# A change to a kernel

A Trainium2 kernel in raw Bass. Each change is traced through the code before it is run; then its result is given, and at the end why.

## The inputs

The reference program's inputs, by name, type and shape:

~~~text
x: float32 [16, 128, 128]
ctx_1024: float32 [16, 77, 128]
g_xattn: float32 [1]
g_ffn: float32 [1]
L0_xattn_Wq: float32 [128, 128]
L0_xattn_Wk: float32 [128, 128]
L0_xattn_Wv: float32 [128, 128]
L0_xattn_gru_wih: float32 [384, 128]
L0_xattn_gru_whh: float32 [384, 128]
L0_xattn_gru_bih: float32 [384]
L0_xattn_gru_bhh: float32 [384]
L0_xattn_slot_norm_w: float32 [128]
L0_xattn_input_norm_w: float32 [128]
L0_ffn_Wg: float32 [128, 8]
L0_ffn_W_in: float32 [8, 128, 512]
L0_ffn_W_out: float32 [8, 256, 128]
~~~

## The kernel

This version passes the check below. Parts that the changes do not touch are left out, as marked.

~~~python
from contextlib import ExitStack
import concourse.bass as bass
from concourse import mybir
F32 = mybir.dt.float32
F32R = mybir.dt.float32r
BF16 = mybir.dt.bfloat16
I32 = mybir.dt.int32
ALU = mybir.AluOpType
ACT = mybir.ActivationFunctionType
AX = mybir.AxisListType
P = 128
D = 128
K = 128
NUM_ITERS = 3
LN_EPS = 1e-5
RMS_EPS = 1e-6
ATTN_EPS = 1e-6
SCALE = D ** -0.5
GB = 4
GN = GB * K
TOPK = 2
def flamingo_block(nc, x, ctx_in, g_xattn, g_ffn, Wq, Wk, Wv, wih, whh, bih, bhh, slot_w, input_w, Wg, W_in, W_out,
                   out):
    B, _, _ = x.shape
    M = ctx_in.shape[1]
    E = Wg.shape[1]
    F = W_out.shape[1]
    G = B // GB
    NS = G * NUM_ITERS
    CAP = -(-TOPK * B * K * 5 // (4 * E))
    CH = CAP // P
    WIN = 2 * CAP
    PAY = 8
    ROW = D + PAY
    TOK1, PR, RK, EX1 = D, D + 1, D + 3, D + 5
    T = B * K
    FC = F // P
    NA = 3
    HALF = [(0, NA), (NA, CH)]
    NCT = [6, 5, 5]
    CT0 = [0, 6, 11]
    FAR = 1.0e5
    assert CAP % P == 0 and K == P and D == P and sum(NCT) == B
    with ExitStack() as st:
        def sb(name, shape, dt=F32):
            return st.enter_context(nc.sbuf_tensor(name, shape, dt))
        def sem(name):
            return st.enter_context(nc.semaphore(name))
        shares = nc.dram_tensor("shares", [TOPK * T, D], F32, kind="Internal").ap()
        windows = nc.dram_tensor("windows", [E * WIN, ROW], F32, kind="Internal").ap()
# ... lines 51 to 81 left out
        score_w = sb("score_w", [P, B, M + E])
# ... lines 83 to 94 left out
        slots0 = sb("slots0", [P, B, D])
        slotsT = sb("slotsT", [P, B, K])
        rstd = sb("rstd", [P, B])
        ssum = sb("ssum", [P, GB])
# ... lines 99 to 113 left out
        narg = sb("narg", [P, GN])
        cand = sb("cand", [P, GN])
        diff = sb("diff", [P, GN])
        gdiff = sb("gdiff", [P, GN])
        x1 = sb("x1", [P, B, D])
# ... lines 119 to 127 left out
        oh = sb("oh", [P, 2, GB, TOPK, E], BF16)
        osum = sb("osum", [P, TOPK * E])
        before = sb("before", [P, G + 1, TOPK * E], BF16)
        earg = sb("earg", [P, GB, E])
        ex = sb("ex", [P, GB, E])
        pz = sb("pz", [P, GB])
        pinv = sb("pinv", [P, GB])
        nmr = sb("nmr", [P, B])
        nw_i = sb("nw_i", [P, GB], I32)
        nw_y = sb("nw_y", [P, GB])
        nw_t = sb("nw_t", [P, GB])
        prod = sb("prod", [P, GB, TOPK, E])
        brow = sb("brow", [P, GB, TOPK])
        far = sb("far", [P, GB, TOPK])
        dest_f = sb("dest_f", [P, GB, TOPK])
        dest = sb("dest", [P, B, TOPK], I32)
        cnt = sb("cnt", [P, E])
        start_f = sb("start_f", [P, E])
        start = sb("start", [P, E], I32)
        win = sb("win", [P, 2, CH, ROW])
        winT = sb("winT", [P, 2, CAP])
        act_a = sb("act_a", [P, 2, NA * P])
        hid = sb("hid", [P, 2, FC, CAP])
        y = sb("y", [P, 2, CH, D])
        m_eq = sb("m_eq", [P, CH, E])
        m_t = sb("m_t", [P, CH])
        m_i = sb("m_i", [P, CH])
        m_d = sb("m_d", [P, CH])
        m_p = sb("m_p", [P, CH, TOPK])
        m_n = sb("m_n", [P, CH])
        m_a = sb("m_a", [P, CH])
        m_b = sb("m_b", [P, CH])
        m_g = sb("m_g", [P, 2, CH])
        m_z = sb("m_z", [P, CH])
        idx = sb("idx", [P, 2, CH], I32)
        bank = [st.enter_context(nc.psum_tensor(f"bank{i}", [P, 512], F32)) for i in range(8)]
        score_ps, turn_ps = bank[0], bank[1]
        hr_ps, hz_ps, hn_ps, xn_ps = bank[4:8]
        def rank_ps(g):
            return bank[3 if g else 0][:, 0:GB * TOPK * E]
        def upd_ps(j):
            return bank[2 + j // 2][:, (j % 2) * 256:(j % 2) * 256 + D + 1]
        names = ("ld_rows ld_wqk ld_wv ld_whh ld_wih ld_wg ld_g consts ident_ok pre_mm pre_act pre_dve cols_ok "
                 "csq_ok csum_ok cms_ok rstdc_ok st0_ok mv0_ok ve0_ok rs0_ok sq0_ok sqe_ok rstd_ready slots0_ok "
                 "hcols_ok biases_ok tg_ok vones_ok "
                 "upd_done upd_out updT_done updT_out state_turned stats_sum sms_ready scores_done scores_out "
                 "scoresT_done nmaxraw_ok nmax_ready exp_done zinv_ok probs_ready asum_ok ainv_ok hn_done hn_out "
                 "r_gate z_gate n_gate r_done z_done rhn_ok narg_ready cand_ready diff_ok gdiff_ok state_ready "
                 "x1_ready st1_ok mv1_ok ve1_ok rs1_ok rows_ready lg_done logit_ok centre_ok wgc_ok std0_ok xw_ok nmr_ok ft earg_ok ex_ok "
                 "oh_ok before_ok rank_out rank_done dest_ok cnt_done start_ok zeroed prefilled scattered "
                 "win_read0 win_read1 winT_done winT_out unit_done gelu_done hid_done outA_done outB_done "
                 "moe idx_ok gate_ok y_ready shared0 shared1 sum_ok out_ready stored ld_win0 ld_win1 ld_wout0 ld_wout1 gate_step w_hi_ok upd_lo_ok hi_ok split_ok").split()
        S = {n: sem(n) for n in names}
        ld_share = [sem(f"ld_share{g}") for g in range(G)]
        ld_ctx = [sem(f"ld_ctx{c}") for c in range(3)]
        ld_x = [sem(f"ld_x{g}") for g in range(G)]
        block = st.enter_context(nc.Block())
        jobs = [("ctxT", 0, 1, "act"), ("params", 0, 0, "dve"), ("slots0T", 0, 4, "act"), ("score_w", 0, 5, "dve"),
                ("ctxT", 1, 2, "act"), ("ctxT", 2, 3, "act"), ("router", 0, 6, "dve"), ("v", 0, 7, "dve"),
                ("slots0T", 1, 4, "act"), ("whhT", 0, 5, "dve"), ("wihT", 0, 6, "dve"), ("v", 1, 2, "dve"),
                ("score_w", 1, 3, "dve"), ("slots0T", 2, 4, "act"), ("v", 2, 7, "dve"), ("score_w", 2, 5, "dve"),
                ("v", 3, 6, "dve"), ("slots0T", 3, 4, "act")]
        FIRST = 7
        def taken(i):
            return S["pre_" + jobs[i][3]], sum(j[3] == jobs[i][3] for j in jobs[:i + 1])
        def job(what, part):
            return [j[:2] for j in jobs].index((what, part))
        UNITS = 2 * FC
        LINKS = 9
        def later(e, first=2):
            return not isinstance(e, int) or e >= first
        def load_shares(eng, g):
            for k, dst in enumerate((slots0, x_tok)):
                r0 = k * T + g * GN
                eng.dma_start(dst[:, g * GB:(g + 1) * GB, :], shares[r0:r0 + GN, :].rearrange("(b p) d -> p b d", p=P))\
                    .then_inc(ld_share[g], 16)
        def store_out(eng, g):
            eng.wait_ge(S["out_ready"], g + 1)
            eng.dma_start(out[g * GB:(g + 1) * GB].rearrange("b p d -> p b d"),
                          x1[:, g * GB:(g + 1) * GB, :]).then_inc(S["stored"], 16)
        @block.sync
        def _(sp):
            def load_ctx(c):
                c0, n = CT0[c], NCT[c]
                sp.dma_start(ctx_tok[:, c0:c0 + n, :], ctx_in[c0:c0 + n].rearrange("b m d -> m b d"))\
                    .then_inc(ld_ctx[c], 16)
# ... lines 214 to 239 left out
            def read_window(e, h):
                first = sp.value_load(start[0:1, e:e + 1] if isinstance(e, int) else start[0:1, bass.ds(e, 1)],
                                      min_val=0, max_val=E * WIN - CAP)
                if later(e):
                    sp.wait_ge(S["winT_done"], e - 1)
                    sp.wait_ge(S["gate_ok"], e - 1)
                sp.dma_start(win[:, h].rearrange("p c r -> p (c r)"),
                             windows[bass.ds(first, CAP), :].rearrange("(p c) r -> p (c r)", c=CH))\
                    .then_inc(S[f"win_read{h}"], 16)
            def load_weights(e0, h, units0):
                e = e0 + h
                sp.wait_ge(S["unit_done"], units0 + (h - 1) * UNITS)
                sp.dma_start(win_w[:, h, :], W_in[bass.ds(e, 1)].rearrange("a d f -> d (a f)"))\
                    .then_inc(S[f"ld_win{h}"], 16)
                sp.wait_ge(S["outB_done"], e - 1)
                sp.dma_start(wout_w[:, h], W_out[bass.ds(e, 1)].rearrange("a (c p) h -> p (a c) h", p=P))\
                    .then_inc(S[f"ld_wout{h}"], 16)
# ... lines 257 to 272 left out
        def _(pool):
# ... lines 274 to 285 left out
            pool.iota(eid[:], [[1, E]], base=0, channel_multiplier=0,
                      allow_small_or_imprecise_dtypes=True).then_inc(S["consts"], 1)
            pool.iota(first_row[:], [[WIN, E]], base=CAP, channel_multiplier=0,
                      allow_small_or_imprecise_dtypes=True).then_inc(S["consts"], 1)
            pool.memset(e_now[:], 0.0).then_inc(S["consts"], 1)
            pool.iota(rows_sb[:, :, TOK1], [[P, B]], base=1, channel_multiplier=1,
                      allow_small_or_imprecise_dtypes=True).then_inc(S["consts"], 1)
            def power(dst, src, n, done):
                pool.tensor_tensor(dst, src, neg_half[0:dst.shape[0], 0:n], ALU.pow).then_inc(done, 1)
            def rstd_x(g):
                pool.wait_ge(S["ve0_ok"], g + 1)
                power(rs0[:, g * GB:(g + 1) * GB], ve0[:, g * GB:(g + 1) * GB], GB, S["rs0_ok"])
            def rstd_slots(g):
                pool.wait_ge(S["sqe_ok"], g + 1)
                power(rstd[:, g * GB:(g + 1) * GB], sq0[:, g * GB:(g + 1) * GB], GB, S["rstd_ready"])
            def rstd_ctx(g):
                c = slice(g * GB, (g + 1) * GB)
                pool.wait_ge(S["csum_ok"], g + 1)
                pool.tensor_scalar(cms[:, c], csum[:, c], 1.0 / D, RMS_EPS, ALU.mult, ALU.add)\
                    .then_inc(S["cms_ok"], 1)
                pool.wait_ge(S["cms_ok"], g + 1)
                power(rstd_c[:, c], cms[:, c], GB, S["rstdc_ok"])
            def split_state(g, before):
                state, hi, lo = (t[:, g * GB:(g + 1) * GB, :].rearrange("p b k -> p (b k)")
                                 for t in (slotsT, state_hi, state_lo))
                pool.tensor_tensor(hi, state, zeros[:, 0:GN], ALU.add).then_inc(S["hi_ok"], 1)
                pool.wait_ge(S["hi_ok"], before + 1)
                pool.tensor_tensor(lo, state, hi, ALU.subtract).then_inc(S["split_ok"], 1)
            def split_first(g):
                pool.wait_ge(*taken(job("slots0T", g)))
                split_state(g, g)
            rstd_x(0)
            rstd_slots(0)
            rstd_x(1)
            rstd_ctx(0)
            rstd_slots(1)
            rstd_x(2)
            rstd_ctx(1)
            rstd_x(3)
            rstd_slots(2)
            split_first(0)
            rstd_ctx(2)
            rstd_slots(3)
            rstd_ctx(3)
            for g in range(1, G):
                split_first(g)
            def step(s, g):
                c = slice((g - 2) % G * GB, (g - 2) % G * GB + GB)
                pool.wait_ge(S["sms_ready"], s - 1)
                power(rstd[:, c], sms[:], GB, S["rstd_ready"])
                pool.wait_ge(S["state_ready"], s - 1)
                split_state((g - 2) % G, s + (G - 2))
            with pool.Fori(2, NS - 2, G) as s0:
                for k in range(G):
                    step(s0 + k, (k + 2) % G)
            for g in range(2):
                pool.wait_ge(S["ve1_ok"], g + 1)
                power(rs1[:, g * GB:(g + 1) * GB], ve1[:, g, :], GB, S["rs1_ok"])
            def place(g):
                pool.wait_ge(S["dest_ok"], g + 1)
                if g == 0:
                    pool.wait_ge(S["zeroed"], 16 * E)
                for b in range(g * GB, (g + 1) * GB):
                    for k in range(TOPK):
                        pool.indirect_dma_start(windows, bass.IndirectOffsetOnAxis(dest[:, b, k:k + 1], 0),
                                                rows_sb[:, b, :], None, bounds_check=E * WIN - 1,
                                                oob_is_err=False).then_inc(S["scattered"], 16)
            for g in range(G):
                place(g)
            pool.wait_ge(S["prefilled"], 16 * TOPK * G)
            for e in range(E):
                for half, (c0, c1) in enumerate(HALF):
                    pool.wait_ge(S["y_ready"], 2 * e + half + 1)
                    for c in range(c0, c1):
                        pool.indirect_dma_start(shares, bass.IndirectOffsetOnAxis(idx[:, e % 2, c:c + 1], 0),
                                                y[:, e % 2, c, :], None, bounds_check=TOPK * T - 1,
                                                oob_is_err=False).then_inc(S[f"shared{e % 2}"], 16)
        @block.scalar
        def _(act):
            def load_x(g):
                act.dma_start(x_tok[:, g * GB:(g + 1) * GB, :],
                              x[g * GB:(g + 1) * GB].rearrange("b p d -> p b d")).then_inc(ld_x[g], 16)
            load_x(0)
            for i, v in enumerate((bih, bhh)):
                act.dma_start(prow[3 * i:3 * i + 3, :], v.rearrange("(c p) -> c p", p=D)).then_inc(S["ld_rows"], 16)
            for g in range(1, G):
                load_x(g)
            act.wait_ge(S["consts"], 1)
            nc.scalar.activation(tg[:, 0:1], neg_half[:, 0:1], ACT.Exp).then_inc(S["tg_ok"], 1)
            def context_squares(g):
                for b in range(g * GB, (g + 1) * GB):
                    act.wait_ge(ld_ctx[0 if b < CT0[1] else 1 if b < CT0[2] else 2], 16)
                    last = nc.scalar.activation(csq[:, b, :], ctx_tok[:, b, :], ACT.Square,
                                                accum_out=csum[:, b:b + 1])
                last.then_inc(S["csum_ok"], 1)
            def take(i):
                what, part, bk, who = jobs[i]
                act.wait_ge(S["pre_mm"], i + 1)
                if what == "ctxT":
                    b0, n = CT0[part], NCT[part]
                    src, dst = bank[bk][:, 0:n * M], ctxT[:, b0:b0 + n, :].rearrange("p b m -> p (b m)")
                elif what == "slots0T":
                    src = bank[bk][:]
                    dst = slotsT[:, part * GB:(part + 1) * GB, :].rearrange("p b k -> p (b k)")
                else:
                    src, hi = bank[bk][:, 0:3 * D], {"whhT": whh_hi, "wihT": wih_hi}[what]
                    nc.scalar.activation(hi[:].rearrange("p c d -> p (c d)"), src, ACT.Copy)\
                        .then_inc(S["w_hi_ok"], 1)
                    return
                nc.scalar.activation(dst, src, ACT.Copy).then_inc(S["pre_act"], 1)
            context_squares(0)
# ... lines 397 to 412 left out
            def stats(s):
                act.wait_ge(S["state_turned"], s - 1)
                act.wait_ge(S["sms_ready"], s - 2)
                for j in range(GB):
                    last = nc.scalar.activation(sjunk[:, j, :], turn_ps[:, j * D:(j + 1) * D], ACT.Square,
                                                accum_out=ssum[:, j:j + 1])
                last.then_inc(S["stats_sum"], 1)
            def candidate(s):
                act.wait_ge(S["narg_ready"], s + 1)
                if not isinstance(s, int) or s >= 1:
                    act.wait_ge(S["state_ready"], s)
                nc.scalar.activation(cand[:], narg[:], ACT.Tanh, bias=cols[:, 2:3]).then_inc(S["cand_ready"], 1)
            def step(s, g, with_stats=True, with_next=True, then=None):
                if with_stats:
                    stats(s)
                if not isinstance(s, int) or s >= 1:
                    candidate(s - 1)
                act.wait_ge(S["updT_done"], s + 1)
                if not isinstance(s, int) or s >= 1:
                    act.wait_ge(S["n_gate"], s)
                nc.scalar.activation(upd_hi[:], bank[2][:], ACT.Copy).then_inc(S["updT_out"], 1)
                if then is not None:
                    rows(then)
                    route_exp(then)
                if with_next:
                    exps(s + 1, (g + 1) % G)
                act.wait_ge(S["hn_done"], s + 1)
                if not isinstance(s, int) or s >= 1:
                    act.wait_ge(S["rhn_ok"], s)
                nc.scalar.activation(hnb[:], hn_ps[:], ACT.Identity, bias=hcols[:, 5:6], scale=0.5)\
                    .then_inc(S["hn_out"], 1)
                act.wait_ge(S["r_gate"], s + 1)
                nc.scalar.activation(tr[:], hr_ps[:], ACT.Tanh, bias=rzb[:, 0:1], scale=0.5).then_inc(S["r_done"], 1)
                act.wait_ge(S["z_gate"], s + 1)
                if not isinstance(s, int) or s >= 1:
                    act.wait_ge(S["gdiff_ok"], s)
                nc.scalar.activation(tz[:], hz_ps[:], ACT.Tanh, bias=rzb[:, 1:2], scale=0.5).then_inc(S["z_done"], 1)
            def rows(g):
                act.wait_ge(S["nmr_ok"], g + 1)
                for b in range(g * GB, (g + 1) * GB):
                    last = nc.scalar.activation(rows_sb[:, b, 0:D], x1[:, b, :], ACT.Identity,
                                                bias=nmr[:, b:b + 1], scale=rs1[:, b:b + 1])
                last.then_inc(S["rows_ready"], 1)
            def route_exp(g):
                act.wait_ge(S["earg_ok"], g + 1)
                act.wait_ge(S["rs1_ok"], g + 1)
                for j in range(GB):
                    last = nc.scalar.activation(ex[:, j, :], earg[:, j, :], ACT.Exp,
                                                scale=rs1[:, g * GB + j:g * GB + j + 1], accum_out=pz[:, j:j + 1])
                last.then_inc(S["ex_ok"], 1)
# ... lines 463 to 472 left out
            for s in range(2):
                step(s, s, with_stats=False)
            with act.Fori(2, NS - 2, G) as s0:
                for k in range(G):
                    step(s0 + k, (k + 2) % G)
            step(NS - 2, 2, with_stats=False)
            step(NS - 1, 3, with_stats=False, with_next=False, then=0)
            candidate(NS - 1)
            rows(1)
            route_exp(1)
# ... lines 483 to 485 left out
            def turn_out(e, h):
                act.wait_ge(S["winT_done"], e + 1)
                if later(e):
                    act.wait_ge(S["unit_done"], (e - 1) * UNITS)
                nc.scalar.activation(winT[:, h, 0:4 * P], bank[4][:], ACT.Copy)
                nc.scalar.activation(winT[:, h, 4 * P:CAP], bank[5][:, 0:CAP - 4 * P], ACT.Copy)\
                    .then_inc(S["winT_out"], 1)
            def expert(e0, h, units0, last=False):
                for u in range(UNITS):
                    half = u // FC
# ... lines 496 to 520 left out
        def _(pe):
            def prepare(i):
                what, part, bk, who = jobs[i]
                for k in range(i):
                    if jobs[k][2] == bk:
                        pe.wait_ge(*taken(k))
                if what == "params":
                    pe.wait_ge(S["ld_rows"], 64)
                    nc.tensor.transpose(bank[bk][:, 0:8], prow[:], ident[0:8, 0:8])
                    pe.wait_ge(S["ld_wqk"], 32)
                    nc.tensor.matmul(bank[bk][:, 256:384], wk_sb[:], wq_sb[:], start=True, stop=True)
                    pe.wait_ge(S["ld_wv"], 16)
                    last = nc.tensor.transpose(bank[bk][:, 128:256], wv_sb[:], ident[:])
                elif what == "ctxT":
                    pe.wait_ge(S["ident_ok"], 2)
                    pe.wait_ge(ld_ctx[part], 16)
                    for n in range(NCT[part]):
                        last = nc.tensor.transpose(bank[bk][:, n * M:(n + 1) * M], ctx_tok[:, CT0[part] + n, :],
                                                   ident[0:M, 0:M])
                elif what == "slots0T":
                    pe.wait_ge(S["slots0_ok"], part + 1)
                    for j in range(GB):
                        last = nc.tensor.transpose(bank[bk][:, j * K:(j + 1) * K], slots0[:, part * GB + j, :],
                                                   ident[:])
                elif what == "router":
                    pe.wait_ge(S["ld_wg"], 16)
                    pe.wait_ge(S["centre_ok"], 1)
                    last = nc.tensor.matmul(bank[bk][:, 0:E], centre[:], wg_sb[:], start=True, stop=True)
                elif what == "score_w":
                    pe.wait_ge(*taken(job("params", 0)))
                    pe.wait_ge(*taken(job("ctxT", part)))
                    b0, n = CT0[part], NCT[part]
                    last = nc.tensor.matmul(bank[bk][:, 0:n * M], mT[:],
                                            ctxT[:, b0:b0 + n, :].rearrange("p b m -> p (b m)"),
                                            start=True, stop=True)
                elif what == "v":
                    pe.wait_ge(*taken(job("params", 0)))
                    last_b = part * GB + GB - 1
                    pe.wait_ge(*taken(job("ctxT", 0 if last_b < CT0[1] else 1 if last_b < CT0[2] else 2)))
                    for j in range(GB):
                        last = nc.tensor.matmul(bank[bk][0:M, j * D:(j + 1) * D], ctxT[:, part * GB + j, :], wvT[:],
                                                start=True, stop=True)
                else:
                    pe.wait_ge(S["ld_" + what[:3]], 16)
                    w = {"whhT": whh_sb, "wihT": wih_sb}[what]
                    for c in range(3):
                        last = nc.tensor.transpose(bank[bk][:, c * D:(c + 1) * D], w[:, c, :], ident[:])
                last.then_inc(S["pre_mm"], 1)
            def score(s, g):
                if not isinstance(s, int) or s >= 1:
                    pe.wait_ge(S["scores_out"], s)
                if not isinstance(s, int) or s >= G:
                    pe.wait_ge(S["state_ready"], s - G + 1)
                for j in range(GB):
                    b = g * GB + j
                    last = nc.tensor.matmul(score_ps[:, j * (M + E):(j + 1) * (M + E)], slotsT[:, b, :], score_w[:, b, :],
                                            start=True, stop=True)
                last.then_inc(S["scores_done"], 1)
            def turn_scores(s, stats_before):
                pe.wait_ge(S["scores_out"], s + 1)
                if stats_before is not None:
                    pe.wait_ge(*stats_before)
                for j in range(GB):
                    last = nc.tensor.transpose(turn_ps[0:M, j * K:(j + 1) * K], scores[:, j, :], ident[:])
                last.then_inc(S["scoresT_done"], 1)
            def turn_state(s, g):
                pe.wait_ge(S["state_ready"], s + 1)
                for j in range(GB):
                    last = nc.tensor.transpose(turn_ps[:, j * D:(j + 1) * D], slotsT[:, g * GB + j, :], ident[:])
                last.then_inc(S["state_turned"], 1)
            def update(s, g):
                pe.wait_ge(S["probs_ready"], s + 1)
                if not isinstance(s, int) or s >= 1:
                    pe.wait_ge(S["upd_lo_ok"], s)
                for j in range(GB):
                    last = nc.tensor.matmul(upd_ps(j), probs[:, g % 2, j, :], v_one[:, g * GB + j, :],
                                            start=True, stop=True)
                last.then_inc(S["upd_done"], 1)
            def turn_update(s):
                pe.wait_ge(S["upd_out"], s + 1)
                for j in range(GB):
                    last = nc.tensor.transpose(bank[2][:, j * K:(j + 1) * K], upd[:, j, :], ident[:])
                last.then_inc(S["updT_done"], 1)
            def product(out, w_hi, w_lo, x_hi, x_lo, start, stop):
                nc.tensor.matmul(out, w_hi, x_hi, start=start, stop=False)
                nc.tensor.matmul(out, w_hi, x_lo, start=False, stop=False)
                return nc.tensor.matmul(out, w_lo, x_hi, start=False, stop=stop)
            def of_state(out, c, g, stop):
                hi, lo = (t[:, g * GB:(g + 1) * GB, :].rearrange("p b k -> p (b k)") for t in (state_hi, state_lo))
                return product(out[:], whh_hi[:, c, :], whh_lo[:, c, :], hi, lo, True, stop)
            def of_update(out, c, start):
                return product(out[:], wih_hi[:, c, :], wih_lo[:, c, :], upd_hi[:], upd_lo[:], start, True)
            def gate_hn(s, g):
                pe.wait_ge(S["split_ok"], s + 1)
                if not isinstance(s, int) or s >= 1:
                    pe.wait_ge(S["hn_out"], s)
                of_state(hn_ps, 2, g, True).then_inc(S["hn_done"], 1)
            def gates_h(s, g):
                if not isinstance(s, int) or s >= 1:
                    pe.wait_ge(S["r_done"], s)
                of_state(hr_ps, 0, g, False)
                if not isinstance(s, int) or s >= 1:
                    pe.wait_ge(S["z_done"], s)
                of_state(hz_ps, 1, g, False)
            def gates_x(s):
                pe.wait_ge(S["upd_lo_ok"], s + 1)
                of_update(hr_ps, 0, False).then_inc(S["r_gate"], 1)
                of_update(hz_ps, 1, False).then_inc(S["z_gate"], 1)
                if not isinstance(s, int) or s >= 1:
                    pe.wait_ge(S["narg_ready"], s)
                of_update(xn_ps, 2, True).then_inc(S["n_gate"], 1)
            def logits(g):
                pe.wait_ge(S["state_ready"], NS - G + g + 1)
                pe.wait_ge(S["scores_out"], NS)
                if g:
                    pe.wait_ge(S["logit_ok"], g)
                    pe.wait_ge(S["rank_out"], 1)
                for j in range(GB):
                    last = nc.tensor.matmul(bank[0][:, 384 + j * E:384 + (j + 1) * E], slotsT[:, g * GB + j, :],
                                            score_w[:, 0, M:M + E], start=True, stop=True)
                last.then_inc(S["lg_done"], 1)
            def ranks(g):
                W = TOPK * E
                o = rank_ps(g)
                now = oh[:, g % 2].rearrange("p t k e -> p (t k e)")
                pe.wait_ge(S["before_ok"], g + 1)
                if g:
                    pe.wait_ge(S["rank_out"], g)
                pe.wait_ge(S["oh_ok"], g + 1)
                nc.tensor.matmul(o, ones_b[:], before[:, g, :].unsqueeze(1).to_broadcast([P, GB, W]),
                                 start=True, stop=False)
                for j in range(1, GB):
                    for k in range(j, GB):
                        nc.tensor.matmul(o[:, k * W:(k + 1) * W], ones_b[:], now[:, (j - 1) * W:j * W],
                                         start=False, stop=False, skip_group_check=True)
                nc.tensor.matmul(o, tri[:], now, start=False, stop=True).then_inc(S["rank_done"], 1)
            for i in range(FIRST):
                prepare(i)
            pe.wait_ge(*taken(job("slots0T", 0)))
            pe.wait_ge(*taken(job("router", 0)))
            score(0, 0)
            for i in range(FIRST, FIRST + 3):
                prepare(i)
            turn_scores(0, None)
            for i in range(FIRST + 3, len(jobs)):
                prepare(i)
            pe.wait_ge(*taken(len(jobs) - 1))
            pe.wait_ge(*taken(job("v", 3)))
            def step(s, g, stats_before):
                if not isinstance(s, int) or s >= 2:
                    pe.wait_ge(S["exp_done"], s + 1)
                    turn_state(s - 2, (g - 2) % G)
                score(s + 1, (g + 1) % G)
                update(s, g)
                turn_scores(s + 1, stats_before)
                gate_hn(s, g)
                turn_update(s)
                gates_h(s, g)
                gates_x(s)
            for s in range(2):
                step(s, s, None)
            with pe.Fori(2, NS - 2, G) as s0:
                for k in range(G):
                    step(s0 + k, (k + 2) % G, (S["stats_sum"], s0 + (k - 1)))
            step(NS - 2, 2, (S["x1_ready"], 1))
            logits(0)
            ranks(0)
            s, g = NS - 1, 3
            pe.wait_ge(S["exp_done"], NS)
            turn_state(s - 2, 1)
            update(s, g)
            gate_hn(s, g)
            turn_update(s)
            gates_h(s, g)
            gates_x(s)
            logits(1)
            ranks(1)
            pe.wait_ge(S["x1_ready"], 2)
            turn_state(NS - 2, 2)
            logits(2)
            ranks(2)
            pe.wait_ge(S["x1_ready"], 3)
            turn_state(NS - 1, 3)
            logits(3)
            ranks(3)
            pe.wait_ge(S["before_ok"], G + 1)
            nc.tensor.matmul(bank[7][:, 0:E], ones_b[:], before[:, G, 0:E], start=True, stop=True)\
                .then_inc(S["cnt_done"], 1)
            def turn_window(e, h, dmas):
                pe.wait_ge(S[f"win_read{h}"], dmas)
                if later(e, 1):
                    pe.wait_ge(S["winT_out"], e)
                for c in range(CH):
                    o = bank[4][:, c * P:(c + 1) * P] if c < 4 else bank[5][:, 0:P]
                    last = nc.tensor.transpose(o, win[:, h, c, 0:D], ident[:])
                last.then_inc(S["winT_done"], 1)
            def unit(e, h, units0, dma0, half, f):
                u = half * FC + f
                q = units0 + (h * UNITS + u)
                c0, c1 = HALF[half][0] * P, HALF[half][1] * P
                if later(q):
                    pe.wait_ge(S["hid_done"], q - 1)
                if u == 0:
                    pe.wait_ge(S[f"ld_win{h}"], dma0 + 16)
                    pe.wait_ge(S["winT_out"], e + 1)
                for k in range(2):
                    last = nc.tensor.matmul(bank[2 * (u % 2) + k][:, 0:c1 - c0],
                                            win_w[:, h, k * F + f * P:k * F + (f + 1) * P],
                                            winT[:, h, c0:c1], start=True, stop=True)
                last.then_inc(S["unit_done"], 1)
            def down(e, h, units0, dma0, half):
                if half == 0:
                    pe.wait_ge(S[f"ld_wout{h}"], dma0 + 16)
                pe.wait_ge(S["hid_done"], units0 + (h * UNITS + (half + 1) * FC))
                for c in range(*HALF[half]):
                    for f in range(FC):
                        last = nc.tensor.matmul(bank[6 + half][:, (c - HALF[half][0]) * D:(c - HALF[half][0] + 1) * D],
                                                hid[:, h, f, c * P:(c + 1) * P], wout_w[:, h, f, :],
                                                start=(f == 0), stop=(f == FC - 1))
                last.then_inc(S["outB_done" if half else "outA_done"], 1)
            def expert(e0, h, units0, dma0, last=False):
                e = e0 + h
                for f in range(FC):
                    unit(e, h, units0, dma0, 0, f)
                if not last:
                    turn_window(e0 + (h + 1), 1 - h, dma0 + (16 + 16 * h))
                for f in range(FC):
                    unit(e, h, units0, dma0, 1, f)
                for half in range(2):
                    down(e, h, units0, dma0, half)
# ... lines 751 to 761 left out
        def _(dve):
            def bc(ap, n):
                return ap.unsqueeze(ap.ndim).to_broadcast(list(ap.shape) + [n])
            nc.vector.memset(before[:, 0, :], 0.0).then_inc(S["before_ok"], 1)
            nc.vector.memset(rows_sb[:, :, D + 1:ROW], 0.0).then_inc(S["vones_ok"], 1)
# ... lines 767 to 785 left out
            def apply_x(g):
                dve.wait_ge(S["rs0_ok"], g + 1)
                for b in range(g * GB, (g + 1) * GB):
                    last = nc.vector.tensor_scalar(slots0[:, b, :], x_tok[:, b, :], mv0[:, b, 0:1], rs0[:, b:b + 1],
                                                   ALU.subtract, ALU.mult)
                last.then_inc(S["slots0_ok"], 1)
                c = slice(g * GB, (g + 1) * GB)
                nc.vector.tensor_tensor(std0[:, c], ve0[:, c], rs0[:, c], ALU.mult).then_inc(S["std0_ok"], 1)
            def take(i):
                what, part, bk, who = jobs[i]
                dve.wait_ge(S["pre_mm"], i + 1)
                if what in ("whhT", "wihT"):
                    hi, lo = {"whhT": (whh_hi, whh_lo), "wihT": (wih_hi, wih_lo)}[what]
                    dve.wait_ge(S["w_hi_ok"], 1 if what == "whhT" else 2)
                    nc.vector.tensor_tensor(lo[:].rearrange("p c d -> p (c d)"), bank[bk][:, 0:3 * D],
                                            hi[:].rearrange("p c d -> p (c d)"), ALU.subtract)\
                        .then_inc(S["pre_dve"], 1)
                elif what == "router":
# ... lines 804 to 834 left out
            def neg_max(s, g):
                dve.wait_ge(S["scoresT_done"], s + 1)
                nc.vector.tensor_reduce(nmax_raw[:], turn_ps[0:M, :].rearrange("p (b k) -> p b k", k=K), AX.X,
                                        ALU.max, negate=True).then_inc(S["nmaxraw_ok"], 1)
                dve.wait_ge(S["nmaxraw_ok"], s + 1)
                if not isinstance(s, int) or s >= 1:
                    dve.wait_ge(S["exp_done"], s)
                nc.vector.tensor_tensor(nmax[:], nmax_raw[:], rstd_c[:, g * GB:(g + 1) * GB], ALU.mult)\
                    .then_inc(S["nmax_ready"], 1)
            def norm_probs(s, g):
                dve.wait_ge(S["exp_done"], s + 1)
                nc.vector.reciprocal(zinv[:], zsum[:]).then_inc(S["zinv_ok"], 1)
                dve.wait_ge(S["zinv_ok"], s + 1)
                nc.vector.tensor_tensor(probs[:, g % 2], probs[:, g % 2], bc(zinv[:], K), ALU.mult)\
                    .then_inc(S["probs_ready"], 1)
            def norm_update(s):
                dve.wait_ge(S["upd_done"], s + 1)
                for h in range(2):
                    src = bank[2 + h][:].rearrange("p (b w) -> p b w", w=256)[:, :, D]
                    last = nc.vector.tensor_scalar(asum[:, 2 * h:2 * h + 2], src, ATTN_EPS, None, ALU.add)
                last.then_inc(S["asum_ok"], 1)
                dve.wait_ge(S["asum_ok"], s + 1)
                nc.vector.reciprocal(ainv[:], asum[:]).then_inc(S["ainv_ok"], 1)
                dve.wait_ge(S["ainv_ok"], s + 1)
                if not isinstance(s, int) or s >= 1:
                    dve.wait_ge(S["updT_done"], s)
                for h in range(2):
                    src = bank[2 + h][:].rearrange("p (b w) -> p b w", w=256)[:, :, 0:D]
                    last = nc.vector.tensor_tensor(upd[:, 2 * h:2 * h + 2, :], src, bc(ainv[:, 2 * h:2 * h + 2], D),
                                                   ALU.mult)
                last.then_inc(S["upd_out"], 1)
            def reset_gate(s):
                dve.wait_ge(S["r_done"], s + 1)
                dve.wait_ge(S["hn_out"], s + 1)
                nc.vector.scalar_tensor_tensor(rhn[:], tr[:], 1.0, hnb[:], ALU.add, ALU.mult)\
                    .then_inc(S["rhn_ok"], 1)
            def cand_arg(s):
                dve.wait_ge(S["n_gate"], s + 1)
                dve.wait_ge(S["rhn_ok"], s + 1)
                if not isinstance(s, int) or s >= 1:
                    dve.wait_ge(S["cand_ready"], s)
                nc.vector.tensor_tensor(narg[:], rhn[:], xn_ps[:], ALU.add).then_inc(S["narg_ready"], 1)
            def new_state(s, g):
                state = slotsT[:, g * GB:(g + 1) * GB, :].rearrange("p b k -> p (b k)")
                dve.wait_ge(S["cand_ready"], s + 1)
                nc.vector.tensor_tensor(diff[:], state, cand[:], ALU.subtract).then_inc(S["diff_ok"], 1)
                dve.wait_ge(S["diff_ok"], s + 1)
                dve.wait_ge(S["z_done"], s + 1)
                nc.vector.scalar_tensor_tensor(gdiff[:], tz[:], 1.0, diff[:], ALU.add, ALU.mult)\
                    .then_inc(S["gdiff_ok"], 1)
                dve.wait_ge(S["gdiff_ok"], s + 1)
                nc.vector.scalar_tensor_tensor(state, gdiff[:], 0.5, cand[:], ALU.mult, ALU.add)\
                    .then_inc(S["state_ready"], 1)
            def low_update(s):
                dve.wait_ge(S["updT_out"], s + 1)
                nc.vector.tensor_tensor(upd_lo[:], bank[2][:], upd_hi[:], ALU.subtract).then_inc(S["upd_lo_ok"], 1)
            def mean_squares(s):
                dve.wait_ge(S["stats_sum"], s - 1)
                nc.vector.tensor_scalar(sms[:], ssum[:], 1.0 / D, RMS_EPS, ALU.mult, ALU.add)\
                    .then_inc(S["sms_ready"], 1)
            def step(s, g, x_round=None):
                scale_scores(s + 1, (g + 1) % G, x_round)
                if not isinstance(s, int) or s >= 1:
                    cand_arg(s - 1)
                norm_update(s)
                neg_max(s + 1, (g + 1) % G)
                low_update(s)
                if not isinstance(s, int) or s >= 1:
                    new_state(s - 1, (g - 1) % G)
                if not isinstance(s, int) or s >= 2:
                    mean_squares(s)
                norm_probs(s + 1, (g + 1) % G)
                reset_gate(s)
            n_ft = [0]
            def link(ins):
                n_ft[0] += 1
                ins.then_inc(S["ft"], 1)
                dve.wait_ge(S["ft"], n_ft[0])
            def residual(g):
                c = slice(g * GB, (g + 1) * GB)
                dve.wait_ge(S["state_turned"], NS - G + g + 1)
                dve.wait_ge(S["tg_ok"], 2)
                nc.vector.scalar_tensor_tensor(x1[:, c, :].rearrange("p b d -> p (b d)"), turn_ps[:], tg[:, 0:1],
                                               x_tok[:, c, :].rearrange("p b d -> p (b d)"), ALU.mult, ALU.add)\
                    .then_inc(S["x1_ready"], 1)
            def moments(g):
                c = slice(g * GB, (g + 1) * GB)
                dve.wait_ge(S["x1_ready"], g + 1)
                for b in range(g * GB, (g + 1) * GB):
                    last = nc.vector.bn_stats(st6[:, b, :], x1[:, b, :])
                link(last)
                for b in range(g * GB, (g + 1) * GB):
                    last = nc.vector.bn_aggr(mv1[:, b, :], st6[:, b, :])
                link(last)
                nc.vector.tensor_scalar(ve1[:, g, :], mv1[:, c, 1], LN_EPS, None, ALU.add).then_inc(S["ve1_ok"], 1)
            def rstd_newton(g):
                dve.wait_ge(S["ve1_ok"], g + 1)
                v = ve1[:, g, :]
                link(nc.vector.tensor_scalar(nw_i[:], v.bitcast(I32), 1, None, ALU.logical_shift_right))
                link(nc.vector.tensor_scalar(nw_y[:].bitcast(I32), nw_i[:], -1.0, float(0x5F3759DF), ALU.mult, ALU.add))
                for i in range(3):
                    link(nc.vector.tensor_tensor(nw_t[:], nw_y[:], nw_y[:], ALU.mult))
                    link(nc.vector.scalar_tensor_tensor(nw_t[:], nw_t[:], -0.5, v, ALU.mult, ALU.mult))
                    dst = rs1[:, g * GB:(g + 1) * GB] if i == 2 else nw_y[:]
                    last = nc.vector.scalar_tensor_tensor(dst, nw_t[:], 1.5, nw_y[:], ALU.add, ALU.mult)
                    if i < 2:
                        link(last)
                last.then_inc(S["rs1_ok"], 1)
            def shift(g):
                c = slice(g * GB, (g + 1) * GB)
                dve.wait_ge(S["rs1_ok"], g + 1)
                nc.vector.scalar_tensor_tensor(nmr[:, c], mv1[:, c, 0], -1.0, rs1[:, c], ALU.mult, ALU.mult)\
                    .then_inc(S["nmr_ok"], 1)
            def choose(g):
                q = g % 2
                dve.wait_ge(S["lg_done"], g + 1)
                dve.wait_ge(S["consts"], 8)
                dve.wait_ge(S["xw_ok"], g + 1)
                nc.vector.scalar_tensor_tensor(logit[:], bank[0][:, 384:384 + GB * E]
                                               .rearrange("p (t e) -> p t e", e=E), tg[:, 0:1],
                                               xw[:, 0, g * GB:(g + 1) * GB, :], ALU.mult, ALU.add)\
                    .then_inc(S["logit_ok"], 1)
                dve.wait_ge(S["logit_ok"], g + 1)
                for j in range(GB):
                    last = nc.vector.max(srt[:, j, :], logit[:, j, :])
                link(last)
                for j in range(GB):
                    last = nc.vector.max_index(who[:, j, :], srt[:, j, :], logit[:, j, :])
                link(last)
                nc.vector.tensor_tensor(oh[:, q], eid[:].unsqueeze(1).unsqueeze(1).to_broadcast([P, GB, TOPK, E]),
                                        bc(who[:, :, 0:TOPK], E), ALU.is_equal).then_inc(S["oh_ok"], 1)
                nc.vector.tensor_tensor(earg[:], srt[:], srt[:, :, 0:1].to_broadcast([P, GB, E]), ALU.subtract)\
                    .then_inc(S["earg_ok"], 1)
                nc.vector.tensor_scalar(brow[:], who[:, :, 0:TOPK], float(WIN), CAP - 1.0, ALU.mult, ALU.add)
                dve.wait_ge(S["oh_ok"], g + 1)
                link(nc.vector.tensor_reduce(osum[:], oh[:, q].rearrange("p t k e -> p (k e) t"), AX.X, ALU.add))
                nc.vector.tensor_tensor(before[:, g + 1, :], before[:, g, :], osum[:], ALU.add)\
                    .then_inc(S["before_ok"], 1)
                nc.vector.tensor_copy(rows_sb[:, g * GB:(g + 1) * GB, EX1], who[:, :, 1])
            def route(g):
                c = slice(g * GB, (g + 1) * GB)
                rk = rows_sb[:, c, RK:RK + TOPK]
                dve.wait_ge(S["rank_done"], g + 1)
                nc.vector.tensor_tensor(prod[:], oh[:, g % 2], rank_ps(g)
                                        .rearrange("p (t k e) -> p t k e", k=TOPK, e=E), ALU.mult)\
                    .then_inc(S["rank_out"], 1)
                dve.wait_ge(S["rank_out"], g + 1)
                link(nc.vector.tensor_reduce(rk, prod[:], AX.X, ALU.add))
                nc.vector.tensor_scalar(far[:], rk, float(CAP), FAR, ALU.is_ge, ALU.mult)
                nc.vector.tensor_tensor(dest_f[:, :, 0], brow[:, :, 0], rk[:, :, 0], ALU.subtract)
                link(nc.vector.scalar_tensor_tensor(dest_f[:, :, 1], rk[:, :, 1], 1.0, brow[:, :, 1], ALU.add,
                                                    ALU.add))
                nc.vector.tensor_tensor(dest[:, c, :], dest_f[:], far[:], ALU.add)
                dve.wait_ge(S["ex_ok"], g + 1)
                link(nc.vector.reciprocal(pinv[:], pz[:]))
                nc.vector.tensor_tensor(rows_sb[:, c, PR:PR + TOPK], ex[:, :, 0:TOPK], bc(pinv[:], TOPK), ALU.mult)\
                    .then_inc(S["dest_ok"], 1)
# ... lines 992 to 1001 left out
            neg_max(0, 0)
            dve.wait_ge(S["vones_ok"], 2)
            take(7)
            norm_x(3)
            apply_x(2)
            norm_probs(0, 0)
            for i in (9, 10, 11, 12):
                take(i)
            nc.vector.tensor_scalar(hcols[:], cols[:, 0:6], 0.5, None, ALU.mult).then_inc(S["hcols_ok"], 1)
            apply_x(3)
            for i in (14, 15, 16):
                take(i)
            dve.wait_ge(S["hcols_ok"], 1)
            nc.vector.tensor_tensor(rzb[:], hcols[:, 0:2], hcols[:, 3:5], ALU.add).then_inc(S["biases_ok"], 1)
            for s in range(2):
                step(s, s, x_round=0)
            with dve.Fori(2, NS - 2, G) as s0:
                later_round = dve.snap((s0 - 2) // G)
                for k in range(G):
                    step(s0 + k, (k + 2) % G, x_round=later_round if k == 0 else None)
            s, g = NS - 2, 2
            scale_scores(s + 1, 3)
            cand_arg(s - 1)
            residual(0)
            norm_update(s)
            neg_max(s + 1, 3)
            low_update(s)
            new_state(s - 1, 1)
            norm_probs(s + 1, 3)
            reset_gate(s)
            choose(0)
            moments(0)
            s, g = NS - 1, 3
            cand_arg(s - 1)
            residual(1)
            shift(0)
            norm_update(s)
            low_update(s)
            moments(1)
            route(0)
            new_state(s - 1, 2)
            choose(1)
            shift(1)
            reset_gate(s)
            cand_arg(s)
            residual(2)
            route(1)
            new_state(s, 3)
            moments(2)
            rstd_newton(2)
            shift(2)
            choose(2)
            residual(3)
            route(2)
            moments(3)
            rstd_newton(3)
            shift(3)
            choose(3)
            route(3)
            dve.wait_ge(S["cnt_done"], 1)
            link(nc.vector.tensor_copy(cnt[:], bank[7][:, 0:E]))
            link(nc.vector.tensor_scalar(start_f[:], cnt[:], float(CAP), None, ALU.min))
            nc.vector.tensor_tensor(start[:], first_row[:], start_f[:], ALU.subtract)\
                .then_inc(S["start_ok"], 1)
            def places(e, h, dma0, shared_before, links0):
                w = win[:, h]
                before = links0 + h * LINKS
                dve.wait_ge(S[f"win_read{h}"], dma0 + 16)
                nc.vector.tensor_tensor(m_eq[:], eid[:].unsqueeze(1).to_broadcast([P, CH, E]),
                                        bc(w[:, :, EX1], E), ALU.is_equal).then_inc(S["gate_step"], 1)
                nc.vector.tensor_scalar(m_b[:], w[:, :, EX1], e_now[:], None, ALU.not_equal)
                dve.wait_ge(S["gate_step"], before + 1)
                nc.vector.tensor_tensor(m_eq[:], m_eq[:], cnt[:].unsqueeze(1).to_broadcast([P, CH, E]),
                                        ALU.mult).then_inc(S["gate_step"], 1)
                nc.vector.tensor_scalar(m_z[:], w[:, :, TOK1], 0.0, FAR, ALU.is_equal, ALU.mult)
                dve.wait_ge(S["gate_step"], before + 2)
                nc.vector.tensor_reduce(m_n[:], m_eq[:], AX.X, ALU.add).then_inc(S["gate_step"], 1)
                nc.vector.tensor_scalar(m_t[:], w[:, :, TOK1], T - 1.0, None, ALU.add)
                nc.vector.scalar_tensor_tensor(m_p[:, :, 0], w[:, :, RK], float(CAP), w[:, :, PR], ALU.is_lt,
                                               ALU.mult)
                dve.wait_ge(S["gate_step"], before + 3)
                nc.vector.tensor_tensor(m_n[:], m_n[:], w[:, :, RK + 1], ALU.add).then_inc(S["gate_step"], 1)
                nc.vector.tensor_scalar(e_now[:], e_now[:], 1.0, None, ALU.add)
                dve.wait_ge(S["gate_step"], before + 4)
                nc.vector.scalar_tensor_tensor(m_p[:, :, 1], m_n[:], float(CAP), w[:, :, PR + 1], ALU.is_lt,
                                               ALU.mult).then_inc(S["gate_step"], 1)
                nc.vector.scalar_tensor_tensor(m_t[:], m_b[:], -float(T), m_t[:], ALU.mult, ALU.add)
                dve.wait_ge(S["gate_step"], before + 5)
                nc.vector.tensor_tensor(m_a[:], m_p[:, :, 0], m_p[:, :, 1], ALU.add)
                nc.vector.tensor_tensor(m_d[:], m_p[:, :, 0], m_p[:, :, 1], ALU.subtract)\
                    .then_inc(S["gate_step"], 1)
                if shared_before is not None:
# ... lines 1094 to 1097 left out
            def gates(h, links0):
                before = links0 + h * LINKS
                dve.wait_ge(S["gate_step"], before + 7)
                nc.vector.reciprocal(m_i[:], m_a[:])
                nc.vector.tensor_tensor(m_d[:], m_d[:], m_b[:], ALU.mult).then_inc(S["gate_step"], 1)
                dve.wait_ge(S["gate_step"], before + 8)
                nc.vector.tensor_tensor(m_d[:], m_d[:], m_p[:, :, 1], ALU.add).then_inc(S["gate_step"], 1)
                dve.wait_ge(S["gate_step"], before + 9)
                nc.vector.scalar_tensor_tensor(m_g[:, h, :], m_d[:], tg[:, 1:2], m_i[:], ALU.mult, ALU.mult)\
                    .then_inc(S["gate_ok"], 1)
# ... lines 1108 to 1144 left out
_INS = ["x", "ctx_1024", "g_xattn", "g_ffn", "L0_xattn_Wq", "L0_xattn_Wk", "L0_xattn_Wv", "L0_xattn_gru_wih",
        "L0_xattn_gru_whh", "L0_xattn_gru_bih", "L0_xattn_gru_bhh", "L0_xattn_slot_norm_w",
        "L0_xattn_input_norm_w", "L0_ffn_Wg", "L0_ffn_W_in", "L0_ffn_W_out"]
def kernel(**inputs):
# ... lines 1149 to 1151 left out
    from concourse.bass_utils import run_bass_kernel_spmd as _run
    nc = _bacc.Bacc("TRN2", target_bir_lowering=False, num_devices=1)
    arrays, args = {}, []
    for name in _INS:
        a = _np.ascontiguousarray(inputs[name])
        arrays[f"in_{name}_dram"] = a
        args.append(nc.dram_tensor(f"in_{name}_dram", a.shape, _mybir.dt.from_np(a.dtype), kind="ExternalInput").ap())
    shape = inputs["x"].shape
    args.append(nc.dram_tensor("out_0_dram", shape, _mybir.dt.float32, kind="ExternalOutput").ap())
    flamingo_block(nc, *args)
    r = _run(nc, [arrays], core_ids=[0])
    return r.results[0]["out_0_dram"]
~~~

## The check

Each version is built for the chip and then run in the instruction-level simulator with its race detector on. The run must end, and the outputs must be finite and agree with the reference within bounds. A version can fail by a data race, a semaphore race, a deadlock, NaN or inf, wrong values, a read of memory that it has not written, or a refusal by the build. The simulator fills memory that was never written with NaN and refuses most reads of bytes that still belong to an earlier tile. The race detector takes semaphore waits and drains, with what follows from them, as order. Queue order serves between TensorE's matmuls and transposes, except in the row-tile case below; on another engine it does not order a compute instruction's write after an earlier compute instruction's read, whatever the distance. It also counts as data races, when nothing orders them, two engines on one PSUM bank and 32-partition quadrant, reads included; two matmuls from different row tiles of one tiling mode into one bank and quadrant; and two Pool instructions in which different Q7 cores both read or both write the same 16 partitions, the cores being counted from each operand's start partition. A wait on an engine's compute instruction covers its earlier compute instructions. Most reads of SBUF or PSUM bytes last written under another tensor's name are refused, padding included.

## Change 1, to the kernel above

~~~diff
--- before.py
+++ after.py
@@ -165,6 +165,8 @@
         hr_ps, hz_ps, hn_ps, xn_ps = bank[4:8]
         def rank_ps(g):
             return bank[3 if g else 0][:, 0:GB * TOPK * E]
+        def state_of(g):
+            return slotsT[:, g * GB:(g + 1) * GB, :].rearrange("p b k -> p (b k)")
         def upd_ps(j):
             return bank[2 + j // 2][:, (j % 2) * 256:(j % 2) * 256 + D + 1]
         names = ("ld_rows ld_wqk ld_wv ld_whh ld_wih ld_wg ld_g consts ident_ok pre_mm pre_act pre_dve cols_ok "
@@ -329,15 +331,21 @@
             rstd_ctx(3)
             for g in range(1, G):
                 split_first(g)
+            def state_diff(s, g):
+                pool.wait_ge(S["cand_ready"], s + 1)
+                pool.tensor_tensor(diff[:], state_of(g), cand[:], ALU.subtract).then_inc(S["diff_ok"], 1)
             def step(s, g):
+                state_diff(s - 1, (g - 1) % G)
                 c = slice((g - 2) % G * GB, (g - 2) % G * GB + GB)
                 pool.wait_ge(S["sms_ready"], s - 1)
                 power(rstd[:, c], sms[:], GB, S["rstd_ready"])
                 pool.wait_ge(S["state_ready"], s - 1)
                 split_state((g - 2) % G, s + (G - 2))
+            state_diff(0, 0)
             with pool.Fori(2, NS - 2, G) as s0:
                 for k in range(G):
                     step(s0 + k, (k + 2) % G)
+            state_diff(NS - 3, 1)
             for g in range(2):
                 pool.wait_ge(S["ve1_ok"], g + 1)
                 power(rs1[:, g * GB:(g + 1) * GB], ve1[:, g, :], GB, S["rs1_ok"])
@@ -666,15 +674,17 @@
                 prepare(i)
             pe.wait_ge(*taken(len(jobs) - 1))
             pe.wait_ge(*taken(job("v", 3)))
-            def step(s, g, stats_before):
+            score(1, 1)
+            def step(s, g, stats_before, more=True):
                 if not isinstance(s, int) or s >= 2:
                     pe.wait_ge(S["exp_done"], s + 1)
                     turn_state(s - 2, (g - 2) % G)
-                score(s + 1, (g + 1) % G)
                 update(s, g)
                 turn_scores(s + 1, stats_before)
+                if more:
+                    score(s + 2, (g + 2) % G)
+                turn_update(s)
                 gate_hn(s, g)
-                turn_update(s)
                 gates_h(s, g)
                 gates_x(s)
             for s in range(2):
@@ -682,7 +692,7 @@
             with pe.Fori(2, NS - 2, G) as s0:
                 for k in range(G):
                     step(s0 + k, (k + 2) % G, (S["stats_sum"], s0 + (k - 1)))
-            step(NS - 2, 2, (S["x1_ready"], 1))
+            step(NS - 2, 2, (S["x1_ready"], 1), more=False)
             logits(0)
             ranks(0)
             s, g = NS - 1, 3
@@ -874,10 +884,11 @@
                 if not isinstance(s, int) or s >= 1:
                     dve.wait_ge(S["cand_ready"], s)
                 nc.vector.tensor_tensor(narg[:], rhn[:], xn_ps[:], ALU.add).then_inc(S["narg_ready"], 1)
+            def state_diff(s, g):
+                dve.wait_ge(S["cand_ready"], s + 1)
+                nc.vector.tensor_tensor(diff[:], state_of(g), cand[:], ALU.subtract).then_inc(S["diff_ok"], 1)
             def new_state(s, g):
-                state = slotsT[:, g * GB:(g + 1) * GB, :].rearrange("p b k -> p (b k)")
-                dve.wait_ge(S["cand_ready"], s + 1)
-                nc.vector.tensor_tensor(diff[:], state, cand[:], ALU.subtract).then_inc(S["diff_ok"], 1)
+                state = state_of(g)
                 dve.wait_ge(S["diff_ok"], s + 1)
                 dve.wait_ge(S["z_done"], s + 1)
                 nc.vector.scalar_tensor_tensor(gdiff[:], tz[:], 1.0, diff[:], ALU.add, ALU.mult)\
@@ -1039,6 +1050,7 @@
             low_update(s)
             moments(1)
             route(0)
+            state_diff(s - 1, 2)
             new_state(s - 1, 2)
             choose(1)
             shift(1)
@@ -1046,6 +1058,7 @@
             cand_arg(s)
             residual(2)
             route(1)
+            state_diff(s, 3)
             new_state(s, 3)
             moments(2)
             rstd_newton(2)
~~~

### Trace

1. Hunks in order.
 - `state_of(g)`: a view of `slotsT` for one group, flattened to [128, 512].
 - Pool: a new `state_diff` reads `slotsT` and `cand`, writes `diff`, waits on `cand_ready` and increments `diff_ok`. It is called before the loop, first in each `step`, and once after the loop.
 - PE: `score(1, 1)` is hoisted. In `step`, `score(s + 2)` now follows `turn_scores(s + 1)`, and `turn_update` precedes `gate_hn`. Touched are bank 0, bank 2, bank 4, `scores_done` and `updT_done`.
 - PE tail: `step(NS - 2, ..., more=False)`.
 - DVE: `new_state` loses its subtract and its `cand_ready` wait. A DVE `state_diff` is called in the tail only, for `s - 1` with s = 11, and for s = 11.

2. Counts of `diff_ok`. The shape gives B = 16 (`sum(NCT) == B`), so G = 4 and NS = 12. Pool calls `state_diff(0, 0)`. The loop runs s0 = 2 and 6, so step s = 2..9 issues diffs 1..8, and `state_diff(NS - 3, 1)` is diff 9. DVE issues 10 and 11. The total is 12, one per `new_state`, and groups agree: step 2 uses group 1, step 9 uses (1-1)%4 = 0 for diff 8, and the last Pool call uses group 1 for diff 9.

3. Two engines increment `diff_ok`: can a wait be met by the wrong one? DVE's first increment comes after `new_state(9)`, which waits for `diff_ok` 10, all ten being Pool's. From then on only DVE increments. That wait closes the handover.

4. `diff` is one buffer: can Pool overwrite it while DVE still reads it for `gdiff`? Pool's write s waits `cand_ready` s+1. `candidate(s)` on ACT waits `state_ready` s, and `new_state(s-1)` reaches that increment after `dve.wait_ge(S["gdiff_ok"], s + 1)` with its own index. The read is complete. For s = 0 there is no earlier reader. DVE's diff 10 follows Pool's diff 9 by `diff_ok` 10, and diff 11 follows `gdiff` 10 by `cand_ready` 12.

5. `cand` and `slotsT`. `candidate(s)` may overwrite `cand` only after `state_ready` s, and `new_state(s-1)` got there through `diff_ok` s, so Pool's read of `cand` has ended. Pool's first read of group 0 sees bytes that ACT wrote in `take`, earlier on ACT than `cand_ready` 1, and a wait on an ACT instruction covers its earlier ones. A later read s needs `new_state(s-4)`, covered by `state_ready` s. DVE writes the state after `diff_ok`, hence after Pool's read.

6. Does the lost direct `cand_ready` wait leave `new_state` uncovered? Its last instruction reads `cand`. Pool's diff waited for `cand_ready` s+1 before issue, and DVE waits for the diff's completion, so the order follows through Pool. `gdiff` reuse also inherits `state_ready` s along that chain.

7. Pool legality: fp32 SBUF operands, `ALU.subtract`, all starting at partition 0, as `split_state` also uses. No PSUM is touched. Cores keep to their own partitions, so no cross-core pair arises.

8. Does Pool block? Step 2 waits `cand_ready` 2: ACT step 2 runs `candidate(1)` after `narg_ready` 2 from DVE step 2, before that step's `new_state(1)`. Then `sms_ready` 1 comes from `mean_squares(2)`, after `new_state(1)`, which Pool's diff 1 has just released. Step 9 likewise: diff 8, `sms_ready` 8, `state_ready` 8. The last diff 9 needs `cand_ready` 10 from ACT step 10, and DVE publishes `narg_ready` 10 before `new_state(9)`. No cycle appears. `rs1` powers follow it, and `moments(0)` comes after `new_state(9)` on DVE.

9. PE scores. Calls are 0, 1, then s+2 for s = 0..9, that is 2..11, twelve in all, with step 10 issuing none. `score(1, 1)` stands after the waits on the last ACT job and on `job("v", 3)`, the last DVE job, so `slotsT` and `score_w` are written. `score(s + 2)` waits `state_ready` s-1 from G on. For s = 2 that is 1, for s = 9 that is 8, each already met by `turn_state(s - 2)`.

10. `scores` buffer: may the earlier `scores_done` let DVE overwrite it before the transposes end? `score(s + 2)` is issued after `turn_scores(s + 1)` on PE. The Trainium skill's TensorE page says matmuls start and complete in program order, and a wait on PE's instruction covers earlier ones. So `scores_done` s+3 still implies that those transposes ended.

11. Bank 0: does score(s+2) collide with DVE reading score(s+1)? The skill's PSUM page makes this an error for bank and quadrant, whatever the address. PE waits `scores_out` s+2. If that increment sits on the last bank-0 read, it closes the question. `scale_scores` also takes `x_round`, evidently for the router columns, and its body is left out. Previously PE also passed later DVE work (`upd_lo_ok`, `state_ready`) before this write; now `scores_out` alone stands between. Whether a router read follows the increment cannot be read from the printed lines.

12. Bank 2 and `turn_update` before `gate_hn`. `turn_update(s)` waits `upd_out` s+1, whose DVE instruction is the last reader of banks 2 and 3. ACT's copy waits `updT_done`, and DVE's `low_update` waits `updT_out`. The next `update` waits `upd_lo_ok`. `upd_hi` is rewritten only after `n_gate` s, and `upd_lo` only after `turn_update(s+1)`, which follows `gates_x(s)` on PE. Bank 6 (`hn_ps`) stays guarded by `hn_out`.

13. PE progress. `turn_update(s)` needs `norm_update(s)`; before it DVE needs `scores_done` s+2 (issued in PE step s-1, or hoisted), `n_gate` s and `updT_done` s, all earlier on PE. `gate_hn(s)` needs `split_ok` s+1: the four first splits serve s = 0..3, and Pool step s brings the count to s+3, so s = 11 is served by Pool step 9.

14. Tail. `logits(0)` waits `scores_out` 12, given by `scale_scores(11)`, which is called without `x_round`. Bank 0 is then free for `logits` and `ranks(0)`. `state_diff(10)` on DVE needs `cand_ready` 11: `narg_ready` 11 was published by `cand_arg(10)` earlier on DVE, and ACT's step 11 waits `state_ready` 10, also earlier. `cand_arg(11)` likewise precedes `state_diff(11)`.

15. Weighing. Printed waits close the new Pool accesses and the reordered transposes. The riskiest access is `score(s + 2)` on bank 0, closed by `pe.wait_ge(S["scores_out"], s)` so far as the unseen increment follows every bank-0 read. If not, a data race there would be the first fault. The forecast is a pass.

Verdict before the run: it passes the check (chance of passing: 69 in 100).

### Result

The version passed the check.

## Why change 1 passed

A near version read memory that it had not written, or went out of bounds:

~~~text
RuntimeError: Attempt to read data for sbuf tensor score_w (id: 41) accessed memory that's partially uninitialized
~~~

From that version to this one:

~~~diff
--- before.py
+++ after.py
@@ -671,10 +671,9 @@
                 prepare(i)
             turn_scores(0, None)
-            pe.wait_ge(*taken(job("slots0T", 1)))
-            score(1, 1)
             for i in range(FIRST + 3, len(jobs)):
                 prepare(i)
             pe.wait_ge(*taken(len(jobs) - 1))
             pe.wait_ge(*taken(job("v", 3)))
+            score(1, 1)
             def step(s, g, stats_before, more=True):
                 if not isinstance(s, int) or s >= 2:
~~~

The place that could most easily break is the hoisted `score(1, 1)`. It reads `score_w[:, b, :]` for batches 4 to 7. With `CT0 = [0, 6, 11]`, batches 4 and 5 belong to part 0 and batches 6 and 7 to part 1. The job `("score_w", 1, 3, "dve")` is index 12.

In the near version the call stood after `turn_scores(0, None)`, when PE had prepared only jobs 0 to 9. Its added wait was `pe.wait_ge(*taken(job("slots0T", 1)))`, which covers `slotsT` but not `score_w`. PE had not even issued job 12's matmul, so the batches of part 1 could not be in `score_w`. The message, `score_w` "partially uninitialized", fits that; it does not name the batches.

Here the call follows all `prepare` calls and `pe.wait_ge(*taken(job("v", 3)))`. That wait asks for 11 `pre_dve` increments, and DVE runs `take(12)` before `take(16)`; by the check's rule a wait on an instruction covers that engine's earlier ones. `taken(len(jobs) - 1)`, 7 `pre_act` increments, covers `slotsT`. The call thus stands where the kernel before the change, in its `step(0, ...)`, first issued it. The deciding rule, that every byte a matmul reads must have been written, comes from the message and the check.

On a chip. No chip run of this version is shown, and a pass in the simulator leaves that open.

The trace in hindsight. The forecast was right. Step 9 decided it: it puts `score(1, 1)` after both waits and concludes that "`slotsT` and `score_w` are written", the point on which the near version failed, though it does not work out that batches 6 and 7 need part 1.

Step 1 is false in "bank 0, bank 2, bank 4": the moved `gate_hn` writes `hn_ps`, which is bank 6 by `bank[4:8]`, as step 12 says.

Steps 10, 11 and 14 rest partly on the left-out `scale_scores`. The pass settles step 11's doubt for the simulator: no bank 0 access by DVE was found unordered with `score(s + 2)`. Step 15 ranked that doubt as the riskiest access, above the hoist.

To carry over. When a matmul call is hoisted out of a software-pipelined loop into its prologue, map each batch it reads to the job that fills it, for every operand, and check that the waits before the call cover the latest of those jobs on each engine that finishes them.
